# A change to a kernel

A Trainium2 kernel in raw Bass for eight cores. Each change is traced through the code before it is run; then its result is given, and at the end why.

## The inputs

From the reference program:

~~~python
kernel_name = 'mk_recurrent_d1_jaxref_1024_cb2ffc'
def setup_inputs(seed: int = 0):
    np.random.seed(seed)
    _w = jnp.asarray
    def _L0_attn_setup():
        import jax, jax.numpy as jnp
        import numpy as np
        HEAD_DIM = 128
        HIDDEN_DIM = 1024
        B, S = (4, 4096)
        key = jax.random.key(seed)
        k_x, k_q, k_k, k_v, k_o = jax.random.split(key, 5)
        scale = 1.0 / np.sqrt(HIDDEN_DIM)
        return {'x': jax.random.normal(k_x, (B, S, HIDDEN_DIM), dtype=jnp.float32), 'head_dim_mask': jnp.ones((HEAD_DIM,), dtype=jnp.int32), 'w_q': jax.random.normal(k_q, (HIDDEN_DIM, HEAD_DIM), dtype=jnp.float32) * scale, 'w_k': jax.random.normal(k_k, (HIDDEN_DIM, HEAD_DIM), dtype=jnp.float32) * scale, 'w_v': jax.random.normal(k_v, (HIDDEN_DIM, HEAD_DIM), dtype=jnp.float32) * scale, 'w_o': jax.random.normal(k_o, (HEAD_DIM, HIDDEN_DIM), dtype=jnp.float32) * (1.0 / np.sqrt(HEAD_DIM))}
    _L0_attn_in = _L0_attn_setup()
    def _L0_ffn_setup():
        import jax, jax.numpy as jnp
        import numpy as np
        INT4_QMAX = 7.0
        def simulate_quantize_int4(w):
            scale = jnp.max(jnp.abs(w)) / INT4_QMAX
            q = jnp.clip(jnp.round(w / scale), -8.0, 7.0)
            return q * scale
        key = jax.random.key(seed)
        k_x, k_w, k_bias, k_a, k_b = jax.random.split(key, 5)
        d_in, features, rank = (1024, 1024, 16)
        x = jax.random.normal(k_x, (4, 8192, d_in), dtype=jnp.float32)
        kernel = jax.random.normal(k_w, (d_in, features), dtype=jnp.float32)
        bias = jax.random.normal(k_bias, (features,), dtype=jnp.float32)
        a = jax.random.normal(k_a, (d_in, rank), dtype=jnp.float32) * (1.0 / np.sqrt(d_in))
        b = jax.random.normal(k_b, (rank, features), dtype=jnp.float32) * 0.01
        return {'x': x, 'kernel': kernel, 'bias': bias, 'a': a, 'b': b}
    _L0_ffn_in = _L0_ffn_setup()
    _d = {
        "L0_attn_x": _L0_attn_in["x"],
        "L0_attn_head_dim_mask": _L0_attn_in["head_dim_mask"],
        "L0_attn_w_q": _L0_attn_in["w_q"],
        "L0_attn_w_k": _L0_attn_in["w_k"],
        "L0_attn_w_v": _L0_attn_in["w_v"],
        "L0_attn_w_o": _L0_attn_in["w_o"],
        "L0_ffn_kernel": _L0_ffn_in["kernel"],
        "L0_ffn_bias": _L0_ffn_in["bias"],
        "L0_ffn_a": _L0_ffn_in["a"],
        "L0_ffn_b": _L0_ffn_in["b"],
    }
    _x0 = _d["L0_attn_x"]
    _d["L0_attn_x"] = jax.random.normal(jax.random.fold_in(jax.random.key(seed), 1), (16, 2048, 1024), dtype=_x0.dtype)
    del _x0
    return _d
~~~

## The kernel

This version passes the check below. Parts that the changes do not touch are left out, as marked.

~~~python
import contextlib
import numpy as np
import concourse.bass as bass
import concourse.mybir as mybir
from concourse.bass_utils import run_bass_kernel_spmd
F32 = mybir.dt.float32
BF16 = mybir.dt.bfloat16
I32 = mybir.dt.int32
Alu = mybir.AluOpType
Act = mybir.ActivationFunctionType
AX = mybir.AxisListType
NCORES = 8
SEQ_PER_CORE = 2
S = 2048
D = 1024
NTB = S // 128
NG = S // 512
NKC = D // 128
VA = 144
C_ATT = float(np.float32(1.0) / np.sqrt(np.float32(128.0)))
LN_EPS = 1e-5
ROUND = 12582912.0
def build_nc():
    nc = bass.Bass("TRN2", target_bir_lowering=False)
    x_hbm = nc.dram_tensor("x", [SEQ_PER_CORE * S, D], F32, kind="ExternalInput")
    mask_hbm = nc.dram_tensor("mask", [128, 1], I32, kind="ExternalInput")
    wq_hbm = nc.dram_tensor("wq", [D, 128], F32, kind="ExternalInput")
    wk_hbm = nc.dram_tensor("wk", [D, 128], F32, kind="ExternalInput")
    wv_hbm = nc.dram_tensor("wv", [D, 128], F32, kind="ExternalInput")
    wo_hbm = nc.dram_tensor("wo", [128, D], F32, kind="ExternalInput")
    kern_hbm = nc.dram_tensor("kern", [D, D], F32, kind="ExternalInput")
    bias_hbm = nc.dram_tensor("fbias", [1, D], F32, kind="ExternalInput")
    a_hbm = nc.dram_tensor("la", [D, 16], F32, kind="ExternalInput")
    b_hbm = nc.dram_tensor("lb", [16, D], F32, kind="ExternalInput")
    y_hbm = nc.dram_tensor("y", [SEQ_PER_CORE * S, D], F32, kind="ExternalOutput")
    ctx = contextlib.ExitStack()
    def sb(name, shape, dtype):
        return ctx.enter_context(nc.sbuf_tensor(name, shape, dtype))
    def sem(name):
        return ctx.enter_context(nc.semaphore(name))
    identf = sb("identf", [128, 128], F32)
# ... lines 42 to 45 left out
    wo_h = sb("wo_h", [128, D], BF16); wo_l = sb("wo_l", [128, D], BF16)
# ... lines 47 to 67 left out
    xTh = sb("xTh", [128, NKC * S], BF16); xTl = sb("xTl", [128, NKC * S], BF16)
    Qh = sb("Qh", [128, S], BF16); Ql = sb("Ql", [128, S], BF16)
    Kh = sb("Kh", [128, S], BF16); Kl = sb("Kl", [128, S], BF16)
    Vh = sb("Vh", [128, S], BF16); Vl = sb("Vl", [128, S], BF16)
    xat = [sb(f"xat{i}", [128, 512], BF16) for i in range(2)]
    xstk = sb("xstk", [128, S], BF16)
    hTh = sb("hTh", [128, 256], BF16); hTl = sb("hTl", [128, 256], BF16)
    G = [sb(f"G{i}", [128, D], F32) for i in range(2)]
    tanh_sb = sb("tanh_sb", [128, D], F32)
    xio = [sb(f"xio{i}", [128, D], F32) for i in range(2)]
    arena = sb("arena", [128, NKC * D], F32)
    A_sb = [arena[:, i * S:(i + 1) * S] for i in range(2)]
    arena_at = nc.lookup_mloc(arena).addr
    ATh = nc.alloc_sbuf_tensor_at("ATh", [128, 16 * 256], BF16, offset=arena_at + 16384)
    ATl = nc.alloc_sbuf_tensor_at("ATl", [128, 16 * 256], BF16, offset=arena_at + 24576)
    wst = G
    a_st = nc.alloc_sbuf_tensor_at("a_st", [128, 128], F32, offset=nc.lookup_mloc(xio[0]).addr)
    iof = nc.alloc_sbuf_tensor_at("iof", [128, 128], I32, offset=nc.lookup_mloc(xio[0]).addr + 512)
    iop = nc.alloc_sbuf_tensor_at("iop", [128, 128], I32, offset=nc.lookup_mloc(xio[0]).addr + 1024)
    krow = nc.alloc_sbuf_tensor_at("krow", [1, 128], F32, offset=nc.lookup_mloc(xio[0]).addr + 1536)
    onesr = nc.alloc_sbuf_tensor_at("onesr", [1, 128], F32, offset=nc.lookup_mloc(xio[0]).addr + 2048)
    b_st = tanh_sb
    PS = ctx.enter_context(nc.psum_tensor("PS", [128, 2048], F32))
    W = [ctx.enter_context(nc.psum_tensor(f"W{i}", [128, 512], F32)) for i in range(4)]
    ld_x = [sem(f"ld_x{i}") for i in range(4)]
    ld_res = [sem(f"ld_res{i}") for i in range(2)]
    st_y = [sem(f"st_y{i}") for i in range(2)]
    ld_w = [sem(f"ld_w{i}") for i in range(2)]
    ld_wv, ld_wo = sem("ld_wv"), sem("ld_wo")
    ld_k = [sem(f"ld_k{i}") for i in range(4)]
    ld_a, ld_mask, ld_b = sem("ld_a"), sem("ld_mask"), sem("ld_b")
    p_tx = sem("p_tx")
    p_q, p_k, p_va, p_xt = sem("p_q"), sem("p_k"), sem("p_va"), sem("p_xt")
    p_kt, p_kb = sem("p_kt"), sem("p_kb")
    p_s = sem("p_s")
    p_ta = sem("p_ta")
    p_f = sem("p_f")
    p_av, p_wo = sem("p_av"), sem("p_wo")
    v_id, v_ones, v_eps, v_mask, v_wom = (
        sem("v_id"), sem("v_ones"), sem("v_eps"), sem("v_mask"), sem("v_wom"))
    v_amax, v_kmax, v_krow, v_kM, v_krec, v_inv, v_sc, v_is = (
        sem("v_amax"), sem("v_kmax"), sem("v_krow"), sem("v_kM"), sem("v_krec"), sem("v_inv"),
        sem("v_sc"), sem("v_is"))
    v_kr, v_kq, v_bh, v_bst = sem("v_kr"), sem("v_kq"), sem("v_bh"), sem("v_bst")
    v_bn, v_mv, v_xn, v_xl = sem("v_bn"), sem("v_mv"), sem("v_xn"), sem("v_xl")
    v_ql, v_kl, v_vl, v_xal, v_xt = (
        sem("v_ql"), sem("v_kl"), sem("v_vl"), sem("v_xal"), sem("v_xt"))
    v_mx, v_nm, v_al, v_as, v_rc, v_rs = (
        sem("v_mx"), sem("v_nm"), sem("v_al"), sem("v_as"), sem("v_rc"), sem("v_rs"))
    v_g, v_hl, v_w = sem("v_g"), sem("v_hl"), sem("v_w")
    a_ln, a_rstd, a_xh = sem("a_ln"), sem("a_rstd"), sem("a_xh")
    a_qh, a_kh, a_vh, a_xah = sem("a_qh"), sem("a_kh"), sem("a_vh"), sem("a_xah")
    a_exp, a_ah, a_th, a_hh = sem("a_exp"), sem("a_ah"), sem("a_th"), sem("a_hh")
    g_iota, g_set, g_whi, g_wlo, g_ahi, g_alo, g_out = (
        sem("g_iota"), sem("g_set"), sem("g_whi"), sem("g_wlo"), sem("g_ahi"), sem("g_alo"),
        sem("g_out"))
    def xT_of(t, b):
        q = b % NTB
        return t.rearrange("p (c t) -> p c t", t=S)[:, :, q * 128:(q + 1) * 128]
    def xT_chunk(t, c, b):
        q = b % NTB
        return t[:, c * S + q * 128:c * S + (q + 1) * 128]
    def chunks(t):
        return t.rearrange("p (c t) -> p c t", t=128)
    def va_of(psum):
        return psum[:, 0:2 * VA].rearrange("p (i n) -> p i n", i=2)
    def AT_of(t, b, h):
        i = b % 2
        return t.rearrange("p (k q) -> p k q", q=256)[:, 8 * h:8 * h + 8, i * 128:(i + 1) * 128]
    def sync_program(e):
        def x_load(b):
            if b >= 4:
                e.wait_ge(v_xn, b - 3)
            e.dma_start(xin[b % 4][:, :], x_hbm[b * 128:(b + 1) * 128, :]).then_inc(ld_x[b % 4], 16)
        def res_load(b):
            if b == 0:
                e.wait_ge(g_alo, 1)
                e.wait_ge(v_id, 2)
                e.wait_ge(v_kM, 1)
                e.wait_ge(p_kb, 1)
            if b >= 2:
                e.wait_ge(st_y[b % 2], 16 * (b // 2))
            e.dma_start(xio[b % 2][:, :], x_hbm[b * 128:(b + 1) * 128, :]).then_inc(ld_res[b % 2], 16)
        for b in range(NTB):
            x_load(b)
        for s in range(SEQ_PER_CORE):
            b0 = s * NTB
            if s == 0:
                for b in range(NTB, NTB + 4):
                    x_load(b)
            else:
                for b in range(b0 + 4, b0 + NTB):
                    x_load(b)
            res_load(b0)
            res_load(b0 + 1)
            for b in range(b0, b0 + NTB):
                e.wait_ge(g_out, b + 1)
                e.dma_start(y_hbm[b * 128:(b + 1) * 128, :], xio[b % 2][:, :]).then_inc(st_y[b % 2], 16)
                if b + 2 < b0 + NTB:
                    res_load(b + 2)
        for i in range(2):
            e.wait_ge(st_y[i], 16 * NTB)
    def tensor_program(e):
        def x_transposes(b):
            e.wait_ge(v_xn, b + 1)
            h = b % 2
            if b == NTB or b == NTB + 1:
                e.wait_ge(v_al, 2 * (NTB - 1) + h + 1)
            elif b >= 2:
                e.wait_ge(v_xl, b - 1)
            for c in range(NKC):
                mm = e.matmul(PS[:, h * 1024 + c * 128:h * 1024 + (c + 1) * 128],
                              xn[h][:, c * 128:(c + 1) * 128], identf[:, :],
                              start=c % 4 == 0, stop=c % 4 == 3, is_transpose=True)
            mm.then_inc(p_tx, 1)
        def proj(g, w_h, w_l, ps, done):
            gc = (g % NG) * 512
            for c in range(NKC):
                e.matmul(ps[:, :], w_h[:, c * 128:(c + 1) * 128],
                         xTh[:, c * S + gc:c * S + gc + 512], start=c == 0, stop=False)
                e.matmul(ps[:, :], w_l[:, c * 128:(c + 1) * 128],
                         xTh[:, c * S + gc:c * S + gc + 512], start=False, stop=False)
                mm = e.matmul(ps[:, :], w_h[:, c * 128:(c + 1) * 128],
                              xTl[:, c * S + gc:c * S + gc + 512], start=False, stop=c == NKC - 1)
            mm.then_inc(done, 1)
        def v_and_xa(g, i):
            ps = W[2 + i]
            for j in range(2):
                b = g * 4 + 2 * i + j
                out = ps[:, j * VA:(j + 1) * VA]
                for c in range(NKC):
                    hi, lo = va_h[:, c * VA:(c + 1) * VA], va_l[:, c * VA:(c + 1) * VA]
                    e.matmul(out, xT_chunk(xTh, c, b), hi, start=c == 0, stop=False)
                    e.matmul(out, xT_chunk(xTh, c, b), lo, start=False, stop=False)
                    mm = e.matmul(out, xT_chunk(xTl, c, b), hi, start=False, stop=c == NKC - 1)
            mm.then_inc(p_va, 1)
        def xa_transposes(g):
            e.wait_ge(v_xal, 2 * g + 2)
            e.wait_ge(v_kl, g + 1)
            if g == 0:
                e.wait_ge(g_set, 7)
            ps = W[1][:, 0:256].bitcast(BF16)
            for i in range(4):
                mm = e.matmul(ps[:, i * 128:(i + 1) * 128], xat[g % 2][:, i * 128:(i + 1) * 128],
                              identb[:, :], start=True, stop=True, is_transpose=True)
            mm.then_inc(p_xt, 1)
        def scores(b):
            q = b % NTB
            qs = slice(q * 128, (q + 1) * 128)
            for j in range(4):
                ks = slice(j * 512, (j + 1) * 512)
                if q == 0:
                    if j == 0:
                        e.wait_ge(v_ql, (b // NTB + 1) * NG)
                        e.wait_ge(v_kl, (b // NTB + 1) * NG)
                    e.wait_ge(v_xl, b + 15 + j // 2)
                else:
                    e.wait_ge(v_al, 2 * (b - 1) + j // 2 + 1)
                e.matmul(PS[:, ks], Qh[:, qs], Kh[:, ks], start=True, stop=False)
                e.matmul(PS[:, ks], Qh[:, qs], Kl[:, ks], start=False, stop=False)
                mm = e.matmul(PS[:, ks], Ql[:, qs], Kh[:, ks], start=False, stop=True)
                if j % 2 == 1:
                    mm.then_inc(p_s, 1)
        def ffn(b, h):
            q = b % NTB
            if b == 0 and h == 0:
                e.wait_ge(v_kq, NKC)
                e.wait_ge(v_bst, 1)
            if q == 0 and h == 0:
                e.wait_ge(v_xt, (b // NTB + 1) * NG)
            if q > 0:
                e.wait_ge(v_g, 2 * (b - 1) + h + 1)
            ps = W[h][:, :]
            for c in range(NKC):
                mv_ = q_sb[:, c * D + h * 512:c * D + (h + 1) * 512]
                e.matmul(ps, xT_chunk(xTh, c, b), mv_, start=c == 0, stop=False)
                e.matmul(ps, xT_chunk(xTl, c, b), mv_, start=False, stop=False)
            e.matmul(ps, xstk[:, q * 128:(q + 1) * 128], bst[:, h * 512:(h + 1) * 512],
                     start=False, stop=True).then_inc(p_f, 1)
        def a_transposes(b):
            for h in range(2):
                e.wait_ge(a_exp, 2 * b + h + 1)
                for k in range(8 * h, 8 * h + 8):
                    mm = e.matmul(PS[:, k * 128:(k + 1) * 128],
                                  A_sb[b % 2][:, k * 128:(k + 1) * 128], identf[:, :],
                                  start=k % 4 == 0, stop=k % 4 == 3, is_transpose=True)
                mm.then_inc(p_ta, 1)
        def av(p):
            e.wait_ge(v_al, 4 * p + 4)
            if p % 8 == 0:
                e.wait_ge(v_vl, (p // 8 + 1) * 8)
                e.wait_ge(v_xal, (p // 8 + 1) * 8)
            else:
                e.wait_ge(v_w, 4 * p)
            out = W[3][:, 0:256]
            for k in range(16):
                vs, at = slice(k * 128, (k + 1) * 128), slice(k * 256, (k + 1) * 256)
                e.matmul(out, Vh[:, vs], ATh[:, at], start=k == 0, stop=False)
                e.matmul(out, Vl[:, vs], ATh[:, at], start=False, stop=False)
                mm = e.matmul(out, Vh[:, vs], ATl[:, at], start=False, stop=k == 15)
            mm.then_inc(p_av, 1)
        def wo(b):
            i = slice((b % 2) * 128, (b % 2 + 1) * 128)
            for h in range(2):
                hs = slice(h * 512, (h + 1) * 512)
                if h == 0:
                    e.wait_ge(v_hl, b // 2 + 1)
                    if b == 0:
                        e.wait_ge(g_wlo, 4)
                    if b % NTB > 0:
                        e.wait_ge(v_w, 2 * (b - 1) + 1)
                elif b % 2 == 1:
                    e.wait_ge(v_w, 2 * b)
                ps = W[2 + h][:, :]
                e.matmul(ps, hTh[:, i], wo_h[:, hs], start=True, stop=False)
                e.matmul(ps, hTh[:, i], wo_l[:, hs], start=False, stop=False)
                e.matmul(ps, hTl[:, i], wo_h[:, hs], start=False, stop=True).then_inc(p_wo, 1)
        e.wait_ge(v_id, 2)
        for b in range(4):
            x_transposes(b)
        for s in range(SEQ_PER_CORE):
            for it in range(NG):
                g = s * NG + it
# ... lines 291 to 293 left out
                if g == 0:
                    e.wait_ge(g_wlo, 1)
                elif it > 0:
                    e.wait_ge(v_ql, g)
                else:
# ... lines 299 to 307 left out
                elif it > 0:
                    e.wait_ge(v_vl, 2 * g - 1)
                    e.wait_ge(v_xal, 2 * g - 1)
                else:
                    e.wait_ge(v_w, 2 * (s * NTB - 1) + 1)
                v_and_xa(g, 0)
                if nb:
                    x_transposes(nb + 1)
                if s == 0 and it == 1:
                    e.wait_ge(v_kmax, 1)
                    e.wait_ge(v_xt, 1)
                    e.matmul(W[1][0:1, 0:128], kmaxc[:, :], identf[:, :], start=True, stop=True,
                             is_transpose=True).then_inc(p_kt, 1)
                if s == 0 and it == 2:
                    e.wait_ge(v_sc, 1)
                    e.wait_ge(v_ones, 1)
                    e.wait_ge(v_xt, 2)
                    e.matmul(W[1][:, 0:3], onesr[0:1, :], ksc[0:1, 0:3], start=True,
                             stop=True).then_inc(p_kb, 1)
                if it > 0:
                    e.wait_ge(v_vl, 2 * g)
                    e.wait_ge(v_xal, 2 * g)
                elif s > 0:
                    e.wait_ge(v_w, 2 * s * NTB)
                v_and_xa(g, 1)
                if nb:
# ... lines 334 to 338 left out
                else:
                    e.wait_ge(v_xt, g)
                if s == 0 and it == 1:
                    e.wait_ge(v_krow, 1)
                if s == 0 and it == 2:
                    e.wait_ge(v_is, 1)
                proj(g, wk_h, wk_l, W[1], p_k)
                if nb:
                    x_transposes(nb + 3)
            xa_transposes(s * NG + NG - 1)
            b0 = s * NTB
            for b in range(b0, b0 + NTB):
                scores(b)
                if b >= b0 + 2:
                    wo(b - 2)
                ffn(b, 0)
                a_transposes(b)
                ffn(b, 1)
                if b % 2 == 1:
                    av(b // 2)
            if s == 0:
                x_transposes(NTB)
                x_transposes(NTB + 1)
            wo(b0 + NTB - 2)
            wo(b0 + NTB - 1)
            if s == 0:
                x_transposes(NTB + 2)
                x_transposes(NTB + 3)
    def vector_program(e):
        def stats(b):
            e.wait_ge(ld_x[b % 4], 16 * (b // 4 + 1))
            r = b % 8 * 12
            if b >= 8:
                e.wait_ge(v_mv, b - 7)
            for h in range(2):
                e.bn_stats(bnst[:, r + h * 6:r + (h + 1) * 6],
                           xin[b % 4][:, h * 512:(h + 1) * 512]).then_inc(v_bn, 1)
            e.wait_ge(v_bn, 2 * b + 2)
            e.bn_aggr(mv[:, 2 * b:2 * b + 2], bnst[:, r:r + 12]).then_inc(v_mv, 1)
        def normalize(b):
            e.wait_ge(a_rstd, b // 4 + 1)
            if b >= 2:
                e.wait_ge(p_tx, b - 1)
            e.tensor_scalar(xn[b % 2][:, :], xin[b % 4][:, :], mv[:, 2 * b:2 * b + 1],
                            rstd[:, b:b + 1], Alu.subtract, Alu.mult).then_inc(v_xn, 1)
        def x_low(b):
            h = b % 2
            e.wait_ge(a_xh, b + 1)
            e.tensor_tensor(xT_of(xTl, b), chunks(PS[:, h * 1024:(h + 1) * 1024]), xT_of(xTh, b),
                            Alu.subtract).then_inc(v_xl, 1)
        def va_low(g, i):
            n = 2 * g + i + 1
# ... lines 391 to 394 left out
            e.tensor_tensor(Vl[:, tb * 128:(tb + 2) * 128].rearrange("p (i n) -> p i n", i=2),
                            src[:, :, 0:128],
                            Vh[:, tb * 128:(tb + 2) * 128].rearrange("p (i n) -> p i n", i=2),
                            Alu.subtract).then_inc(v_vl, 1)
            xv = xat[g % 2][:, i * 256:(i + 1) * 256].rearrange("p (i n) -> p i n", i=2)
            e.tensor_tensor(xv[:, :, 16:32], src[:, :, 128:144], xv[:, :, 0:16],
                            Alu.subtract).then_inc(v_xal, 1)
        def xa_copy(g):
            gc = (g % NG) * 512
            e.wait_ge(p_xt, g + 1)
            e.tensor_copy(xstk[:, gc:gc + 512], W[1][:, 0:256].bitcast(BF16)).then_inc(v_xt, 1)
        def kernel_max(i):
            e.wait_ge(ld_k[i], 16)
            e.tensor_reduce(km[:, 2 * i:2 * i + 2],
                            arena[:, i * 2048:(i + 1) * 2048].rearrange("p (c n) -> p c n", c=2),
                            AX.X, Alu.max, apply_absolute_value=True).then_inc(v_amax, 1)
        def kernel_chunk(c):
            ch = arena[:, c * D:(c + 1) * D]
            e.tensor_scalar(ch, ch, invsc[:, 0:1], ROUND, Alu.mult, Alu.add).then_inc(v_kr, 1)
            e.wait_ge(v_kr, c + 1)
            e.tensor_scalar(q_sb[:, c * D:(c + 1) * D], ch, ROUND, None,
                            Alu.subtract).then_inc(v_kq, 1)
        def stacked_b():
            e.wait_ge(ld_b, 16 * 5)
            e.tensor_scalar(bst[:, :], b_st[:, :], invsc[:, 0:1], None, Alu.mult).then_inc(v_bh, 1)
            e.wait_ge(v_bh, 1)
            e.scalar_tensor_tensor(bst[32:64, :], b_st[32:64, :], invsc[32:64, 0:1], bst[32:64, :],
                                   Alu.mult, Alu.subtract)
            e.scalar_tensor_tensor(bst[96:128, :], b_st[96:128, :], invsc[96:128, 0:1],
                                   bst[96:128, :], Alu.mult, Alu.subtract).then_inc(v_bst, 1)
        def w_half(b, h):
            e.wait_ge(p_wo, 2 * b + h + 1)
            hs = slice(h * 512, (h + 1) * 512)
            if h == 0:
                e.wait_ge(v_rs, b + 1)
                e.wait_ge(v_g, 2 * b + 2)
            e.scalar_tensor_tensor(G[b % 2][:, hs], W[2 + h][:, :], rs[:, b:b + 1],
                                   G[b % 2][:, hs], Alu.mult, Alu.mult).then_inc(v_w, 1)
        def gate(b, h):
            hs = slice(h * 512, (h + 1) * 512)
            e.wait_ge(a_th, 2 * b + h + 1)
            if h == 0 and b >= 2:
                e.wait_ge(g_out, b - 1)
            if b < 2 and h == 0:
                e.wait_ge(g_wlo, 4)
            e.scalar_tensor_tensor(G[b % 2][:, hs], tanh_sb[:, hs], 1.0, W[h][:, :], Alu.add,
                                   Alu.mult).then_inc(v_g, 1)
        def h_low(p):
            e.wait_ge(a_hh, p + 1)
            e.tensor_tensor(hTl[:, :], W[3][:, 0:256], hTh[:, :], Alu.subtract).then_inc(v_hl, 1)
        e.wait_ge(g_iota, 1)
        e.tensor_tensor(identf[:, :], iof[:, :], iop[:, :], Alu.is_equal).then_inc(v_id, 1)
        e.tensor_tensor(identb[:, :], iof[:, :], iop[:, :], Alu.is_equal).then_inc(v_id, 1)
        e.memset(onesr[:, :], 1.0).then_inc(v_ones, 1)
        e.memset(epsb[:, :], LN_EPS).then_inc(v_eps, 1)
        for b in range(4):
# ... lines 451 to 455 left out
        for s in range(SEQ_PER_CORE):
            b0 = s * NTB
            x_low(b0)
            normalize(b0 + 2)
            x_low(b0 + 1)
            normalize(b0 + 3)
            x_low(b0 + 2)
# ... lines 463 to 470 left out
            for it in range(NG):
# ... lines 472 to 478 left out
                e.scalar_tensor_tensor(Ql[:, qcols], W[0][:, :], C_ATT, Qh[:, qcols], Alu.mult,
                                       Alu.subtract).then_inc(v_ql, 1)
                if nb:
                    x_low(nb)
# ... lines 483 to 516 left out
                e.tensor_tensor(Kl[:, qcols], W[1][:, :], Kh[:, qcols],
                                Alu.subtract).then_inc(v_kl, 1)
                if nb:
                    x_low(nb + 3)
# ... lines 521 to 523 left out
                if s == 0 and it == 2:
                    e.wait_ge(v_is, 1)
                    stacked_b()
                    for c in range(4):
                        kernel_chunk(c)
                if s == 0 and it == 3:
                    for c in range(4, 8):
                        kernel_chunk(c)
            xa_copy(s * NG + NG - 1)
            for b in range(b0, b0 + NTB):
                i = b % 2
                for h in range(2):
                    e.wait_ge(p_s, 2 * b + h + 1)
                    e.tensor_reduce(nm2[:, 2 * i + h:2 * i + h + 1], PS[:, h * 1024:(h + 1) * 1024],
                                    AX.X, Alu.max).then_inc(v_mx, 1)
                e.wait_ge(v_mx, 2 * b + 2)
                e.tensor_reduce(nmax[:, i:i + 1], nm2[:, 2 * i:2 * i + 2], AX.X, Alu.max,
                                negate=True).then_inc(v_nm, 1)
                if b >= b0 + 2:
                    w_half(b - 2, 0)
                    w_half(b - 2, 1)
                gate(b, 0)
                for h in range(2):
                    e.wait_ge(a_ah, 2 * b + h + 1)
                    e.tensor_tensor(AT_of(ATl, b, h), chunks(PS[:, h * 1024:(h + 1) * 1024]),
                                    AT_of(ATh, b, h), Alu.subtract).then_inc(v_al, 1)
                e.tensor_tensor(asum[:, i:i + 1], asum2[:, 2 * i:2 * i + 1],
                                asum2[:, 2 * i + 1:2 * i + 2], Alu.add).then_inc(v_as, 1)
                e.wait_ge(v_as, b + 1)
                e.reciprocal(arec[:, i:i + 1], asum[:, i:i + 1]).then_inc(v_rc, 1)
                e.wait_ge(v_rc, b + 1)
                e.tensor_scalar(rs[:, b:b + 1], arec[:, i:i + 1], invsc[:, 2:3], None,
                                Alu.mult).then_inc(v_rs, 1)
                gate(b, 1)
                if i == 1:
                    h_low(b // 2)
                if s == 0 and b == NTB - 3:
                    for n in range(NTB, NTB + 4):
                        stats(n)
            if s == 0:
                normalize(NTB)
                normalize(NTB + 1)
            for b in (b0 + NTB - 2, b0 + NTB - 1):
                w_half(b, 0)
                w_half(b, 1)
    def scalar_program(e):
        def inv_std(g):
            e.wait_ge(v_mv, 4 * g + 4)
            if g == 0:
                e.wait_ge(v_eps, 1)
            if g > 0:
                e.wait_ge(a_rstd, g)
            var = mv[:, 8 * g:8 * g + 8].rearrange("p (b n) -> p b n", n=2)[:, :, 1]
            e.activation(lnv[:, :], var, Act.Ln, bias=epsb[:, 0:1], scale=1.0).then_inc(a_ln, 1)
            e.wait_ge(a_ln, g + 1)
            e.activation(rstd[:, 4 * g:4 * g + 4], lnv[:, :], Act.Exp, bias=0.0,
                         scale=-0.5).then_inc(a_rstd, 1)
        def x_high(b):
            h = b % 2
            e.wait_ge(p_tx, b + 1)
            e.copy(xT_of(xTh, b), chunks(PS[:, h * 1024:(h + 1) * 1024])).then_inc(a_xh, 1)
        def va_high(g, i):
            tb = (g % NG) * 4 + 2 * i
            src = va_of(W[2 + i])
            e.wait_ge(p_va, 2 * g + i + 1)
            e.copy(Vh[:, tb * 128:(tb + 2) * 128].rearrange("p (i n) -> p i n", i=2),
                   src[:, :, 0:128]).then_inc(a_vh, 1)
            if g >= 2:
                e.wait_ge(p_xt, g - 1)
            elif g == 0 and i == 0:
                e.wait_ge(g_set, 3)
            xv = xat[g % 2][:, i * 256:(i + 1) * 256].rearrange("p (i n) -> p i n", i=2)
            e.copy(xv[:, :, 0:16], src[:, :, 128:144])
            e.copy(xv[:, :, 32:48], src[:, :, 128:144]).then_inc(a_xah, 1)
        e.dma_start(wst[0].rearrange("p (c n) -> p c n", c=NKC),
                    wq_hbm.rearrange("(c p) n -> p c n", p=128)).then_inc(ld_w[0], 16)
# ... lines 600 to 605 left out
        for s in range(SEQ_PER_CORE):
# ... lines 607 to 610 left out
            for it in range(NG):
# ... lines 612 to 625 left out
                e.wait_ge(p_k, g + 1)
                e.copy(Kh[:, qcols], W[1][:, :]).then_inc(a_kh, 1)
                if nb:
                    x_high(nb + 3)
                if it + 2 < NG:
                    inv_std(g + 2)
            for b in range(b0, b0 + NTB):
                i = b % 2
                for h in range(2):
                    if h == 0:
                        e.wait_ge(v_nm, b + 1)
                        if b == 0:
                            e.wait_ge(v_kq, NKC)
                        if b >= 2:
                            e.wait_ge(p_ta, 2 * b - 2)
                            e.wait_ge(v_as, b - 1)
                    e.activation(A_sb[i][:, h * 1024:(h + 1) * 1024],
                                 PS[:, h * 1024:(h + 1) * 1024], Act.Exp, bias=nmax[:, i:i + 1],
                                 scale=1.0,
                                 accum_out=asum2[:, 2 * i + h:2 * i + h + 1]).then_inc(a_exp, 1)
                def gate_tanh(h):
                    hs = slice(h * 512, (h + 1) * 512)
                    e.wait_ge(p_f, 2 * b + h + 1)
                    if b == 0:
                        e.wait_ge(v_bst, 1)
                    else:
                        e.wait_ge(v_g, 2 * b + h - 1)
                    e.activation(tanh_sb[:, hs], W[h][:, :], Act.Tanh, bias=0.0,
                                 scale=invsc[:, 2:3]).then_inc(a_th, 1)
                gate_tanh(0)
                for h in range(2):
                    e.wait_ge(p_ta, 2 * b + h + 1)
                    if i == 0 and h == 0 and b >= 2:
                        e.wait_ge(p_av, b // 2)
                    e.copy(AT_of(ATh, b, h),
                           chunks(PS[:, h * 1024:(h + 1) * 1024])).then_inc(a_ah, 1)
                gate_tanh(1)
                if i == 1:
                    e.wait_ge(p_av, b // 2 + 1)
                    e.copy(hTh[:, :], W[3][:, 0:256]).then_inc(a_hh, 1)
                if s == 0 and b == NTB - 2:
                    inv_std(NG)
    def gpsimd_program(e):
        e.iota(iof[:, :], [[1, 128]], channel_multiplier=0)
        e.iota(iop[:, :], [[0, 128]], channel_multiplier=1).then_inc(g_iota, 1)
        e.memset(b_st[:, :], 0.0).then_inc(g_set, 1)
        e.wait_ge(g_set, 1)
        for r in range(3):
            e.dma_start(b_st[16 * r:16 * r + 16, :], b_hbm[:, :]).then_inc(ld_b, 16)
        for r in (64, 96):
            e.dma_start(b_st[r:r + 1, :], bias_hbm[:, :]).then_inc(ld_b, 16)
        e.wait_ge(ld_w[0], 16)
        e.tensor_copy(wq_h[:, :], wst[0][:, :]).then_inc(g_whi, 1)
        e.wait_ge(g_whi, 1)
        e.tensor_tensor(wq_l[:, :], wst[0][:, :], wq_h[:, :], Alu.subtract).then_inc(g_wlo, 1)
        e.wait_ge(g_wlo, 1)
        e.dma_start(wst[0].rearrange("p (c n) -> p c n", c=NKC),
                    wv_hbm.rearrange("(c p) n -> p c n", p=128)).then_inc(ld_wv, 16)
        e.wait_ge(ld_w[1], 16)
        e.tensor_copy(wk_h[:, :], wst[1][:, :]).then_inc(g_whi, 1)
        e.wait_ge(g_whi, 2)
        e.tensor_tensor(wk_l[:, :], wst[1][:, :], wk_h[:, :], Alu.subtract).then_inc(g_wlo, 1)
        e.wait_ge(g_wlo, 2)
        e.dma_start(wst[1][:, :], wo_hbm[:, :]).then_inc(ld_wo, 16)
        ah = va_h.rearrange("p (c n) -> p c n", n=VA)[:, :, 128:VA]
        al = va_l.rearrange("p (c n) -> p c n", n=VA)[:, :, 128:VA]
        av_ = a_st.rearrange("p (c r) -> p c r", c=NKC)
        e.wait_ge(ld_a, 16)
        e.tensor_copy(ah, av_).then_inc(g_ahi, 1)
        e.wait_ge(g_ahi, 1)
        e.tensor_tensor(al, av_, ah, Alu.subtract).then_inc(g_alo, 1)
        vh = va_h.rearrange("p (c n) -> p c n", n=VA)[:, :, 0:128]
        vl = va_l.rearrange("p (c n) -> p c n", n=VA)[:, :, 0:128]
        e.wait_ge(ld_wv, 16)
        e.tensor_copy(vh, chunks(wst[0])).then_inc(g_whi, 1)
        e.wait_ge(g_whi, 3)
        e.tensor_tensor(vl, chunks(wst[0]), vh, Alu.subtract).then_inc(g_wlo, 1)
        for t in xat:
            tv = t.rearrange("p (i n) -> p i n", i=4)
            e.memset(t[:, :], 0.0).then_inc(g_set, 1)
        e.wait_ge(g_set, 3)
        for t in xat:
            tv = t.rearrange("p (i n) -> p i n", i=4)
            e.memset(tv[:, :, 64:65], 1.0).then_inc(g_set, 1)
            e.memset(tv[:, :, 96:97], 1.0).then_inc(g_set, 1)
        for i in range(4):
            e.dma_start(arena[:, i * 2048:(i + 1) * 2048].rearrange("p (c n) -> p c n", c=2),
                        kern_hbm[i * 256:(i + 1) * 256, :].rearrange("(c p) n -> p c n", p=128)
                        ).then_inc(ld_k[i], 16)
        e.wait_ge(v_wom, 1)
        e.tensor_copy(wo_h[:, :], wst[1][:, :]).then_inc(g_whi, 1)
        e.wait_ge(g_whi, 4)
        e.tensor_tensor(wo_l[:, :], wst[1][:, :], wo_h[:, :], Alu.subtract).then_inc(g_wlo, 1)
        for b in range(SEQ_PER_CORE * NTB):
            e.wait_ge(v_w, 2 * b + 2)
            e.wait_ge(ld_res[b % 2], 16 * (b // 2 + 1))
            e.tensor_tensor(xio[b % 2][:, :], G[b % 2][:, :], xio[b % 2][:, :],
                            Alu.add).then_inc(g_out, 1)
    with ctx:
        with nc.Block() as block:
# ... lines 726 to 731 left out
_NC_CACHE = None
def kernel(L0_attn_x, L0_attn_head_dim_mask, L0_attn_w_q, L0_attn_w_k,
# ... lines 734 to 748 left out
    if _NC_CACHE is None:
        _NC_CACHE = build_nc()
# ... lines 751 to 765 left out
~~~

## The check

Each version is built for the chip and then run in the instruction-level simulator with its race detector on. The run must end, and the outputs must be finite and agree with the reference within bounds. A version can fail by a data race, a semaphore race, a deadlock, NaN or inf, wrong values, a read of memory that it has not written, or a refusal by the build. The simulator fills memory that was never written with NaN and refuses most reads of bytes that still belong to an earlier tile. The race detector takes semaphore waits and drains, with what follows from them, as order. Queue order serves between TensorE's matmuls and transposes, except in the row-tile case below; on another engine it does not order a compute instruction's write after an earlier compute instruction's read, whatever the distance. It also counts as data races, when nothing orders them, two engines on one PSUM bank and 32-partition quadrant, reads included; two matmuls from different row tiles of one tiling mode into one bank and quadrant; and two Pool instructions in which different Q7 cores both read or both write the same 16 partitions, the cores being counted from each operand's start partition. A wait on an engine's compute instruction covers its earlier compute instructions. Most reads of SBUF or PSUM bytes last written under another tensor's name are refused, padding included.

## Change 1, to the kernel above

~~~diff
--- before.py
+++ after.py
@@ -71,15 +71,19 @@
     Vh = sb("Vh", [128, S], BF16); Vl = sb("Vl", [128, S], BF16)
     xat = [sb(f"xat{i}", [128, 512], BF16) for i in range(2)]
     xstk = sb("xstk", [128, S], BF16)
-    hTh = sb("hTh", [128, 256], BF16); hTl = sb("hTl", [128, 256], BF16)
+    hTh = sb("hTh", [128, 128], BF16); hTl = sb("hTl", [128, 128], BF16)
     G = [sb(f"G{i}", [128, D], F32) for i in range(2)]
     tanh_sb = sb("tanh_sb", [128, D], F32)
     xio = [sb(f"xio{i}", [128, D], F32) for i in range(2)]
     arena = sb("arena", [128, NKC * D], F32)
-    A_sb = [arena[:, i * S:(i + 1) * S] for i in range(2)]
     arena_at = nc.lookup_mloc(arena).addr
-    ATh = nc.alloc_sbuf_tensor_at("ATh", [128, 16 * 256], BF16, offset=arena_at + 16384)
-    ATl = nc.alloc_sbuf_tensor_at("ATl", [128, 16 * 256], BF16, offset=arena_at + 24576)
+    A_sb = nc.alloc_sbuf_tensor_at("A_sb", [128, S], F32, offset=arena_at)
+    Ah = nc.alloc_sbuf_tensor_at("Ah", [128, S], BF16, offset=arena_at + 8192)
+    Al = nc.alloc_sbuf_tensor_at("Al", [128, S], BF16, offset=arena_at + 12288)
+    ATh = [nc.alloc_sbuf_tensor_at(f"ATh{i}", [128, S], BF16, offset=arena_at + 16384 + 4096 * i)
+           for i in range(2)]
+    ATl = [nc.alloc_sbuf_tensor_at(f"ATl{i}", [128, S], BF16, offset=arena_at + 24576 + 4096 * i)
+           for i in range(2)]
     wst = G
     a_st = nc.alloc_sbuf_tensor_at("a_st", [128, 128], F32, offset=nc.lookup_mloc(xio[0]).addr)
     iof = nc.alloc_sbuf_tensor_at("iof", [128, 128], I32, offset=nc.lookup_mloc(xio[0]).addr + 512)
@@ -96,11 +100,11 @@
     ld_wv, ld_wo = sem("ld_wv"), sem("ld_wo")
     ld_k = [sem(f"ld_k{i}") for i in range(4)]
     ld_a, ld_mask, ld_b = sem("ld_a"), sem("ld_mask"), sem("ld_b")
+    t_a = [sem(f"t_a{i}") for i in range(2)]
     p_tx = sem("p_tx")
     p_q, p_k, p_va, p_xt = sem("p_q"), sem("p_k"), sem("p_va"), sem("p_xt")
     p_kt, p_kb = sem("p_kt"), sem("p_kb")
     p_s = sem("p_s")
-    p_ta = sem("p_ta")
     p_f = sem("p_f")
     p_av, p_wo = sem("p_av"), sem("p_wo")
     v_id, v_ones, v_eps, v_mask, v_wom = (
@@ -131,9 +135,6 @@
         return t.rearrange("p (c t) -> p c t", t=128)
     def va_of(psum):
         return psum[:, 0:2 * VA].rearrange("p (i n) -> p i n", i=2)
-    def AT_of(t, b, h):
-        i = b % 2
-        return t.rearrange("p (k q) -> p k q", q=256)[:, 8 * h:8 * h + 8, i * 128:(i + 1) * 128]
     def sync_program(e):
         def x_load(b):
             if b >= 4:
@@ -148,6 +149,17 @@
             if b >= 2:
                 e.wait_ge(st_y[b % 2], 16 * (b // 2))
             e.dma_start(xio[b % 2][:, :], x_hbm[b * 128:(b + 1) * 128, :]).then_inc(ld_res[b % 2], 16)
+        def a_transposes(b):
+            for h in range(2):
+                hs = slice(h * 1024, (h + 1) * 1024)
+                e.wait_ge(v_al, 2 * b + h + 1)
+                if b >= 2:
+                    e.wait_ge(p_av, b - 1)
+                e.dma_start_transpose(chunks(ATh[b % 2][:, hs]), Ah[:, hs]).then_inc(t_a[h], 16)
+                e.dma_start_transpose(chunks(ATl[b % 2][:, hs]), Al[:, hs]).then_inc(t_a[h], 16)
+        def y_store(b):
+            e.wait_ge(g_out, b + 1)
+            e.dma_start(y_hbm[b * 128:(b + 1) * 128, :], xio[b % 2][:, :]).then_inc(st_y[b % 2], 16)
         for b in range(NTB):
             x_load(b)
         for s in range(SEQ_PER_CORE):
@@ -158,13 +170,13 @@
             else:
                 for b in range(b0 + 4, b0 + NTB):
                     x_load(b)
-            res_load(b0)
-            res_load(b0 + 1)
             for b in range(b0, b0 + NTB):
-                e.wait_ge(g_out, b + 1)
-                e.dma_start(y_hbm[b * 128:(b + 1) * 128, :], xio[b % 2][:, :]).then_inc(st_y[b % 2], 16)
-                if b + 2 < b0 + NTB:
-                    res_load(b + 2)
+                if b >= b0 + 2:
+                    y_store(b - 2)
+                a_transposes(b)
+                res_load(b)
+            y_store(b0 + NTB - 2)
+            y_store(b0 + NTB - 1)
         for i in range(2):
             e.wait_ge(st_y[i], 16 * NTB)
     def tensor_program(e):
@@ -172,7 +184,7 @@
             e.wait_ge(v_xn, b + 1)
             h = b % 2
             if b == NTB or b == NTB + 1:
-                e.wait_ge(v_al, 2 * (NTB - 1) + h + 1)
+                e.wait_ge(a_exp, 2 * (NTB - 1) + h + 1)
             elif b >= 2:
                 e.wait_ge(v_xl, b - 1)
             for c in range(NKC):
@@ -222,7 +234,7 @@
                         e.wait_ge(v_kl, (b // NTB + 1) * NG)
                     e.wait_ge(v_xl, b + 15 + j // 2)
                 else:
-                    e.wait_ge(v_al, 2 * (b - 1) + j // 2 + 1)
+                    e.wait_ge(a_exp, 2 * (b - 1) + j // 2 + 1)
                 e.matmul(PS[:, ks], Qh[:, qs], Kh[:, ks], start=True, stop=False)
                 e.matmul(PS[:, ks], Qh[:, qs], Kl[:, ks], start=False, stop=False)
                 mm = e.matmul(PS[:, ks], Ql[:, qs], Kh[:, ks], start=False, stop=True)
@@ -244,44 +256,35 @@
                 e.matmul(ps, xT_chunk(xTl, c, b), mv_, start=False, stop=False)
             e.matmul(ps, xstk[:, q * 128:(q + 1) * 128], bst[:, h * 512:(h + 1) * 512],
                      start=False, stop=True).then_inc(p_f, 1)
-        def a_transposes(b):
-            for h in range(2):
-                e.wait_ge(a_exp, 2 * b + h + 1)
-                for k in range(8 * h, 8 * h + 8):
-                    mm = e.matmul(PS[:, k * 128:(k + 1) * 128],
-                                  A_sb[b % 2][:, k * 128:(k + 1) * 128], identf[:, :],
-                                  start=k % 4 == 0, stop=k % 4 == 3, is_transpose=True)
-                mm.then_inc(p_ta, 1)
-        def av(p):
-            e.wait_ge(v_al, 4 * p + 4)
-            if p % 8 == 0:
-                e.wait_ge(v_vl, (p // 8 + 1) * 8)
-                e.wait_ge(v_xal, (p // 8 + 1) * 8)
+        def av(b):
+            if b % NTB == 0:
+                e.wait_ge(v_vl, (b // NTB + 1) * 8)
+                e.wait_ge(v_xal, (b // NTB + 1) * 8)
             else:
-                e.wait_ge(v_w, 4 * p)
-            out = W[3][:, 0:256]
+                e.wait_ge(v_w, 2 * b)
+                e.wait_ge(v_hl, b)
+            out = W[3][:, 0:128]
             for k in range(16):
-                vs, at = slice(k * 128, (k + 1) * 128), slice(k * 256, (k + 1) * 256)
-                e.matmul(out, Vh[:, vs], ATh[:, at], start=k == 0, stop=False)
-                e.matmul(out, Vl[:, vs], ATh[:, at], start=False, stop=False)
-                mm = e.matmul(out, Vh[:, vs], ATl[:, at], start=False, stop=k == 15)
+                ks = slice(k * 128, (k + 1) * 128)
+                if k % 8 == 0:
+                    e.wait_ge(t_a[k // 8], 32 * (b + 1))
+                e.matmul(out, Vh[:, ks], ATh[b % 2][:, ks], start=k == 0, stop=False)
+                e.matmul(out, Vl[:, ks], ATh[b % 2][:, ks], start=False, stop=False)
+                mm = e.matmul(out, Vh[:, ks], ATl[b % 2][:, ks], start=False, stop=k == 15)
             mm.then_inc(p_av, 1)
         def wo(b):
-            i = slice((b % 2) * 128, (b % 2 + 1) * 128)
             for h in range(2):
                 hs = slice(h * 512, (h + 1) * 512)
                 if h == 0:
-                    e.wait_ge(v_hl, b // 2 + 1)
+                    e.wait_ge(v_hl, b + 1)
                     if b == 0:
                         e.wait_ge(g_wlo, 4)
                     if b % NTB > 0:
                         e.wait_ge(v_w, 2 * (b - 1) + 1)
-                elif b % 2 == 1:
-                    e.wait_ge(v_w, 2 * b)
                 ps = W[2 + h][:, :]
-                e.matmul(ps, hTh[:, i], wo_h[:, hs], start=True, stop=False)
-                e.matmul(ps, hTh[:, i], wo_l[:, hs], start=False, stop=False)
-                e.matmul(ps, hTl[:, i], wo_h[:, hs], start=False, stop=True).then_inc(p_wo, 1)
+                e.matmul(ps, hTh[:, :], wo_h[:, hs], start=True, stop=False)
+                e.matmul(ps, hTh[:, :], wo_l[:, hs], start=False, stop=False)
+                e.matmul(ps, hTl[:, :], wo_h[:, hs], start=False, stop=True).then_inc(p_wo, 1)
         e.wait_ge(v_id, 2)
         for b in range(4):
             x_transposes(b)
@@ -352,14 +355,14 @@
                 if b >= b0 + 2:
                     wo(b - 2)
                 ffn(b, 0)
-                a_transposes(b)
                 ffn(b, 1)
-                if b % 2 == 1:
-                    av(b // 2)
+                if b > b0:
+                    av(b - 1)
             if s == 0:
                 x_transposes(NTB)
                 x_transposes(NTB + 1)
             wo(b0 + NTB - 2)
+            av(b0 + NTB - 1)
             wo(b0 + NTB - 1)
             if s == 0:
                 x_transposes(NTB + 2)
@@ -439,9 +442,9 @@
                 e.wait_ge(g_wlo, 4)
             e.scalar_tensor_tensor(G[b % 2][:, hs], tanh_sb[:, hs], 1.0, W[h][:, :], Alu.add,
                                    Alu.mult).then_inc(v_g, 1)
-        def h_low(p):
-            e.wait_ge(a_hh, p + 1)
-            e.tensor_tensor(hTl[:, :], W[3][:, 0:256], hTh[:, :], Alu.subtract).then_inc(v_hl, 1)
+        def h_low(b):
+            e.wait_ge(a_hh, b + 1)
+            e.tensor_tensor(hTl[:, :], W[3][:, 0:128], hTh[:, :], Alu.subtract).then_inc(v_hl, 1)
         e.wait_ge(g_iota, 1)
         e.tensor_tensor(identf[:, :], iof[:, :], iop[:, :], Alu.is_equal).then_inc(v_id, 1)
         e.tensor_tensor(identb[:, :], iof[:, :], iop[:, :], Alu.is_equal).then_inc(v_id, 1)
@@ -542,11 +545,14 @@
                 if b >= b0 + 2:
                     w_half(b - 2, 0)
                     w_half(b - 2, 1)
+                for h in range(2):
+                    hs = slice(h * 1024, (h + 1) * 1024)
+                    e.wait_ge(a_ah, 2 * b + h + 1)
+                    if b >= 1:
+                        e.wait_ge(t_a[h], 32 * b)
+                    e.tensor_tensor(Al[:, hs], A_sb[:, hs], Ah[:, hs],
+                                    Alu.subtract).then_inc(v_al, 1)
                 gate(b, 0)
-                for h in range(2):
-                    e.wait_ge(a_ah, 2 * b + h + 1)
-                    e.tensor_tensor(AT_of(ATl, b, h), chunks(PS[:, h * 1024:(h + 1) * 1024]),
-                                    AT_of(ATh, b, h), Alu.subtract).then_inc(v_al, 1)
                 e.tensor_tensor(asum[:, i:i + 1], asum2[:, 2 * i:2 * i + 1],
                                 asum2[:, 2 * i + 1:2 * i + 2], Alu.add).then_inc(v_as, 1)
                 e.wait_ge(v_as, b + 1)
@@ -555,17 +561,19 @@
                 e.tensor_scalar(rs[:, b:b + 1], arec[:, i:i + 1], invsc[:, 2:3], None,
                                 Alu.mult).then_inc(v_rs, 1)
                 gate(b, 1)
-                if i == 1:
-                    h_low(b // 2)
+                if b > b0:
+                    h_low(b - 1)
                 if s == 0 and b == NTB - 3:
                     for n in range(NTB, NTB + 4):
                         stats(n)
             if s == 0:
                 normalize(NTB)
                 normalize(NTB + 1)
-            for b in (b0 + NTB - 2, b0 + NTB - 1):
-                w_half(b, 0)
-                w_half(b, 1)
+            w_half(b0 + NTB - 2, 0)
+            w_half(b0 + NTB - 2, 1)
+            h_low(b0 + NTB - 1)
+            w_half(b0 + NTB - 1, 0)
+            w_half(b0 + NTB - 1, 1)
     def scalar_program(e):
         def inv_std(g):
             e.wait_ge(v_mv, 4 * g + 4)
@@ -582,6 +590,11 @@
             h = b % 2
             e.wait_ge(p_tx, b + 1)
             e.copy(xT_of(xTh, b), chunks(PS[:, h * 1024:(h + 1) * 1024])).then_inc(a_xh, 1)
+        def h_high(b):
+            e.wait_ge(p_av, b + 1)
+            if b >= 1:
+                e.wait_ge(p_wo, 2 * b)
+            e.copy(hTh[:, :], W[3][:, 0:128]).then_inc(a_hh, 1)
         def va_high(g, i):
             tb = (g % NG) * 4 + 2 * i
             src = va_of(W[2 + i])
@@ -636,10 +649,11 @@
                         e.wait_ge(v_nm, b + 1)
                         if b == 0:
                             e.wait_ge(v_kq, NKC)
+                        if b >= 1:
+                            e.wait_ge(v_al, 2 * b)
                         if b >= 2:
-                            e.wait_ge(p_ta, 2 * b - 2)
                             e.wait_ge(v_as, b - 1)
-                    e.activation(A_sb[i][:, h * 1024:(h + 1) * 1024],
+                    e.activation(A_sb[:, h * 1024:(h + 1) * 1024],
                                  PS[:, h * 1024:(h + 1) * 1024], Act.Exp, bias=nmax[:, i:i + 1],
                                  scale=1.0,
                                  accum_out=asum2[:, 2 * i + h:2 * i + h + 1]).then_inc(a_exp, 1)
@@ -652,19 +666,19 @@
                         e.wait_ge(v_g, 2 * b + h - 1)
                     e.activation(tanh_sb[:, hs], W[h][:, :], Act.Tanh, bias=0.0,
                                  scale=invsc[:, 2:3]).then_inc(a_th, 1)
+                for h in range(2):
+                    hs = slice(h * 1024, (h + 1) * 1024)
+                    e.wait_ge(a_exp, 2 * b + h + 1)
+                    if b >= 1:
+                        e.wait_ge(t_a[h], 32 * b)
+                    e.copy(Ah[:, hs], A_sb[:, hs]).then_inc(a_ah, 1)
                 gate_tanh(0)
-                for h in range(2):
-                    e.wait_ge(p_ta, 2 * b + h + 1)
-                    if i == 0 and h == 0 and b >= 2:
-                        e.wait_ge(p_av, b // 2)
-                    e.copy(AT_of(ATh, b, h),
-                           chunks(PS[:, h * 1024:(h + 1) * 1024])).then_inc(a_ah, 1)
                 gate_tanh(1)
-                if i == 1:
-                    e.wait_ge(p_av, b // 2 + 1)
-                    e.copy(hTh[:, :], W[3][:, 0:256]).then_inc(a_hh, 1)
+                if b > b0:
+                    h_high(b - 1)
                 if s == 0 and b == NTB - 2:
                     inv_std(NG)
+            h_high(b0 + NTB - 1)
     def gpsimd_program(e):
         e.iota(iof[:, :], [[1, 128]], channel_multiplier=0)
         e.iota(iop[:, :], [[0, 128]], channel_multiplier=1).then_inc(g_iota, 1)
~~~

### Trace

1. Hunks in order.
- Buffers: `hTh`/`hTl` go to [128,128]. `A_sb` becomes one fp32 tensor at arena+0. `Ah` sits at +8192, `Al` at +12288, `ATh[0..1]` at +16384/+20480, `ATl[0..1]` at +24576/+28672.
- Semaphores: `t_a[0..1]` are new and `p_ta` is gone. `AT_of` is gone.
- sync: adds `a_transposes` (DMA transposes) and `y_store`, and reorders loads and stores.
- tensor: `x_transposes(16/17)` and `scores` wait on `a_exp`. PE transposes go. `av` runs per block, one block late. `wo` loses its h=1 wait.
- vector: the `Al` subtraction reads `A_sb` and comes before `gate(b,0)`. `h_low` runs per block.
- scalar: adds `h_high`, a `v_al` wait before exp, and an SBUF-to-SBUF `Ah` copy before `gate_tanh(0)`.

2. Layout. Each [128,2048] BF16 tensor takes 4096 bytes. `ATl[1]` ends at 28672+4096 = 32768, which is the arena's 8*1024*4 bytes. `A_sb` takes 8192. The seven areas are disjoint.

3. Can new names overwrite live arena data? The last arena readers are the `kernel_chunk` pairs, ending in `v_kq` 8. Scalar at b=0 has `e.wait_ge(v_kq, NKC)` before the first exp, so `A_sb` and `Ah` follow it. Vector writes `Al` over bytes it read itself, where queue order alone does not serve. Its `wait_ge(a_ah, 1)` follows scalar's `v_kq` wait and gives the order. The DMAs wait `v_al`, which is later still. Every read of `A_sb`, `Ah`, `Al`, `ATh` and `ATl` follows a write under that same name. The arena is not used again in s=1.

4. `A_sb` now has one slot. Exp(b) waits `v_al, 2*b`, so both `Al` subtractions of b-1 have finished. Each of those waited `a_ah`, so the `Ah` copies of b-1 are finished too. At b=1 the value is 2, at b=16 it is 32. The copy's own read after exp has `wait_ge(a_exp, 2*b+h+1)`. Closed.

5. Rewriting `Ah` and `Al`. Per block and half, two DMAs add 16 each to `t_a[h]`. Before rewriting half h for block b, scalar and vector each wait `t_a[h] >= 32*b`. For b=1 this is 32, for b=31 it is 992. Both transposes of b-1 have therefore finished reading. Half h has its own semaphore, so the other half cannot fill the count.

6. Can increments of two blocks mix on `t_a[h]`? The Trainium skill's DMA page warns that two DMAs sharing a semaphore can satisfy a partial count. Here the waits are only for multiples of 32, covering both. DMAs of b+1 need `v_al` 2(b+1)+h+1, whose producer waited `t_a[h] >= 32*(b+1)`. No increment of a later block can come before the earlier block's full count. `av(b)` waits 32*(b+1), which exactly the pairs up to b make.

7. `ATh[b%2]` reuse. `a_transposes(b)` waits `p_av, b-1`, which means `av(b-2)` is complete. At b=2 this is `p_av` 1, `av(0)`. The slot is free. The RAW edge is `av`'s `t_a[k // 8]` wait at k=0 and k=8.

8. Is the transpose legal and does it give the right layout? BF16, 128 partitions, SBUF destination, issued from SP, offsets multiples of 2048 bytes: the skill's X-bar conditions (2-byte dtype, partitions a multiple of 16, 32-byte alignment, HWDGE) hold if the arena base is aligned. The input is [128,1024] and the output view is [128,8,128]; the needed meaning is out[p,c,q] = in[q, c*128+p]. `av` takes chunk k of `ATh` as keys on partitions and queries on columns, matching `Vh[:, ks]`. The skill does not say how the builder maps a three-dimensional output, so a small risk stays. All transposes are on one stream, SP, so the two-stream corruption does not arise.

9. PS banks. Scores(b) half j//2 waits `a_exp` 2(b-1)+j//2+1. Vector's max reads of b-1 precede `v_nm`, which that exp waited for. Nothing else reads PS afterwards, because `Al` now reads SBUF. `x_transposes(16)` waits `a_exp` 31 and (17) waits 32, the last exps of block 15. Bank sharing is ordered.

10. W[3] and the h buffers. Middle case b=5: `av(5)` runs in tensor iteration 6 after `wo(4)`. It waits `v_w` 10 (`w_half(4,1)` has read W[3]) and `v_hl` 5. `h_high(5)` waits `p_av` 6 and `p_wo` 10, so `wo(4)` has finished with `hTh`/`hTl`. `h_low(5)` waits `a_hh` 6. `wo(5)` waits `v_hl` 6 and `v_w` 9, the latter freeing W[2]. W[3] for its h=1 was freed by `av(5)`'s `v_w` 10 wait and by `v_hl` 6, so the removed wait is replaced. Block 0 and block 16 have no `v_w` wait in `av`. There `v_vl`/`v_xal` 8 or 16 cover the projection readers, vector's surely; scalar's order lies in `va_low`, partly left out.

11. Does the new order close a cycle? In iteration b:
- Tensor: scores(b), `wo(b-2)`, ffn, `av(b-1)`. `wo(b-2)` needs `h_low(b-2)`, issued at the end of vector iteration b-1.
- That needs `h_high(b-2)`, in scalar iteration b-1, and `av(b-2)`, in tensor iteration b-1.
- `av(b-1)` needs `w_half(b-2,1)`, early in vector iteration b, which needs only `wo(b-2)`, already issued.
- Sync: `y_store(b-2)` needs `g_out` b-1, so `w_half(b-2)` and `res_load(b-2)`, both earlier; then `a_transposes(b)` needs `Al(b)`, which needs `Ah(b)`, exp(b) and the DMAs of b-1.
- `gate(b,0)` needs `g_out` b-1, which depends on neither it nor the stores of b-2.
No cycle.

12. First trips. `a_transposes(0)` now precedes `res_load(0)`, whose waits on `g_alo`, `v_id`, `v_kM`, `p_kb` are met in setup. At b=2, `y_store(0)` needs `g_out` 1, met by `w_half(0,1)` and `ld_res[0]` 16. `res_load(2)` waits `st_y[0]` 16, that store. Slots and counts agree.

13. Last trips of s=0. Vector: `normalize(16)`, `(17)`, `w_half(14)`, `h_low(15)`, `w_half(15)`. Tensor: `x_transposes(16)`, `(17)`, `wo(14)`, `av(15)`, `wo(15)`. `av(15)` waits `v_w` 30 and `v_hl` 15. `h_high(15)` after scalar's loop waits `p_av` 16 and `p_wo` 30. `h_low(15)` waits `a_hh` 16, and `wo(15)` waits `v_hl` 16 and `v_w` 29. `inv_std(4)` at scalar b=14 supplies `a_rstd` 5 for `normalize(16)`. `y_store(15)` waits `g_out` 16, then `x_load(20)` waits `v_xn` 17. All are reachable. `x_transposes(18)` waits `v_xl` 17 from vector's s=1 opening, and `x_high(16)` then follows `h_high(15)`. No ring. At s=1 the last `y_store(31)` gives `st_y` 256 on both parities.

14. Small state. `asum` reads `asum2` after `a_ah` 2b+2, which follows both exps. `nmax` and `nm2` slots reused at b were consumed by exp(b-2), finished before vector's `a_ah` wait of b-2. `tanh_sb` halves keep their `v_g` waits. `G` reuse keeps `g_out`. No new use of PSUM by Pool or DMA.

15. Values. A is split into bf16 high and low parts as before, now from the same fp32 data before transposing; the three products and the row sum are unchanged. Chunk order in `av` matches.

16. Weighing. No fault found. The riskiest new access is the three-dimensional transposed DMA into `ATh`/`ATl`; its ordering is closed by `e.wait_ge(t_a[k // 8], 32 * (b + 1))` and by `e.wait_ge(p_av, b - 1)`, while its shape mapping rests on the builder. The forecast is that the version passes.

Verdict before the run: it passes the check (chance of passing: 83 in 100).

### Result

The version passed the check. It also gave the right result on a Trainium2 chip.

## Why change 1 passed

A near version failed with a semaphore race:

~~~text
SemaphoreRace: Activation (I-7256) waits for semaphore $119 t_a0 >= 32, which can be met by SP (I-95) (incremented it to 16), SP (I-96) (incremented it to 32) and also by SP (I-98) (incremented it to 48), SP (I-99) (incremented it to 64): on hardware the wait may pass after either.
~~~

From that version to this one:

~~~diff
--- before.py
+++ after.py
@@ -156,6 +156,6 @@
                 if b >= 2:
                     e.wait_ge(p_av, b - 1)
-                e.dma_start_transpose(chunks(ATh[b % 2][:, hs]), Ah[:, hs]).then_inc(t_a[b % 2], 16)
-                e.dma_start_transpose(chunks(ATl[b % 2][:, hs]), Al[:, hs]).then_inc(t_a[b % 2], 16)
+                e.dma_start_transpose(chunks(ATh[b % 2][:, hs]), Ah[:, hs]).then_inc(t_a[h], 16)
+                e.dma_start_transpose(chunks(ATl[b % 2][:, hs]), Al[:, hs]).then_inc(t_a[h], 16)
         def y_store(b):
             e.wait_ge(g_out, b + 1)
@@ -258,5 +258,4 @@
                      start=False, stop=True).then_inc(p_f, 1)
         def av(b):
-            e.wait_ge(t_a[b % 2], 64 * (b // 2 + 1))
             if b % NTB == 0:
                 e.wait_ge(v_vl, (b // NTB + 1) * 8)
@@ -268,4 +267,6 @@
             for k in range(16):
                 ks = slice(k * 128, (k + 1) * 128)
+                if k % 8 == 0:
+                    e.wait_ge(t_a[k // 8], 32 * (b + 1))
                 e.matmul(out, Vh[:, ks], ATh[b % 2][:, ks], start=k == 0, stop=False)
                 e.matmul(out, Vl[:, ks], ATh[b % 2][:, ks], start=False, stop=False)
@@ -549,5 +550,5 @@
                     e.wait_ge(a_ah, 2 * b + h + 1)
                     if b >= 1:
-                        e.wait_ge(t_a[(b - 1) % 2], 64 * ((b - 1) // 2) + 32 * (h + 1))
+                        e.wait_ge(t_a[h], 32 * b)
                     e.tensor_tensor(Al[:, hs], A_sb[:, hs], Ah[:, hs],
                                     Alu.subtract).then_inc(v_al, 1)
@@ -670,5 +671,5 @@
                     e.wait_ge(a_exp, 2 * b + h + 1)
                     if b >= 1:
-                        e.wait_ge(t_a[(b - 1) % 2], 64 * ((b - 1) // 2) + 32 * (h + 1))
+                        e.wait_ge(t_a[h], 32 * b)
                     e.copy(Ah[:, hs], A_sb[:, hs]).then_inc(a_ah, 1)
                 gate_tanh(0)
~~~

The easiest place to break is the completion count that frees `Ah` and `Al`. Each block issues four DMA transposes, a pair per half, and the pairs can be in flight together.

In the near version both pairs raised `t_a[b % 2]`. At b=1, h=0 the printed formula gives `t_a[0] >= 32`, meant for half 0 of block 0. The message shows Activation's wait on `t_a0 >= 32` met by SP I-95 and I-96 or by I-98 and I-99. Their increments take `t_a0` to 16, 32, 48 and 64, so they are block 0's four transposes: by issue order, the half-0 pair and then the half-1 pair. Nothing orders the second pair's increments after the first's completion. The Trainium skill's DMA page states the deciding rule: queue order is not completion order, and DMAs in flight on one semaphore can fill each other's count. The message confirms it.

This version uses `.then_inc(t_a[h], 16)`, so a half's count holds only its own pairs. `e.wait_ge(t_a[h], 32 * b)` covers both members of every pair up to b-1. The pair of block b is issued only after `e.wait_ge(v_al, 2 * b + h + 1)`, and the subtraction behind that count itself waited for `t_a[h] >= 32 * b`. No later pair can fill an earlier count. `av` waits per half for `32 * (b + 1)`.

The trace in hindsight. Step 6 decided it: separate halves, waits at multiples of 32, and no pair of b+1 before the full count of b. Step 5 had already named the halves as the danger.

Step 14 is false in one point: "nmax and nm2 slots reused at b were consumed by exp(b-2)". Exp reads only `nmax`; `nm2` is read by Vector's own `tensor_reduce` into `nmax`, which signals `v_nm`. Exp waits `v_nm, b + 1`, so the ordering found still holds.

Step 13 is false where it says that `y_store(31)` gives `st_y` 256 on both parities. `y_store(31)` raises only `st_y[1]`; `st_y[0]` reaches 256 through `y_store(30)`. Both stores are issued, so the final waits are still met.

Step 11 says that `w_half(b-2,1)` "needs only `wo(b-2)`". The first half, which runs before it on Vector, also waits for `v_rs` and `v_g`. Vector raised both counts in earlier iterations, so no cycle arises.

Step 10 left scalar's projection reads to the left-out part of `va_low`. Step 8 left the builder's mapping of the three-dimensional transpose output open; the passing simulator run and the right result on the chip settle it for this shape.

To carry over. When transposes move from TensorE to DMA, check for each partial-count wait that every increment it does not count is ordered after the wait or after the increments it counts: concurrent pairs whose counts are waited for separately need their own semaphores, and the next pair must be gated on the full earlier count or on the wait itself.
